# A change to a kernel

A Trainium2 kernel in Tile for eight cores. Each change is traced through the code before it is run; then its result is given, and at the end why.

## The inputs

From the reference program:

~~~python
kernel_name = 'mk_prb_d1_jaxref_r8_3ff0d7'
~~~

The reference program's inputs, by name, type and shape, before any split over the cores:

~~~text
L0_attn_x: bfloat16 [2, 1024, 128]
L0_attn_Wq: bfloat16 [128, 128]
L0_attn_bq: bfloat16 [128]
L0_attn_Wk: bfloat16 [128, 32]
L0_attn_bk: bfloat16 [32]
L0_attn_Wv: bfloat16 [128, 32]
L0_attn_bv: bfloat16 [32]
L0_attn_Wo: bfloat16 [128, 128]
L0_attn_bo: bfloat16 [128]
L0_ffn_Wg: bfloat16 [8, 128]
L0_ffn_W1: bfloat16 [8, 256, 128]
L0_ffn_b1: bfloat16 [8, 256]
L0_ffn_W2: bfloat16 [8, 256, 128]
L0_ffn_b2: bfloat16 [8, 256]
L0_ffn_W3: bfloat16 [8, 128, 256]
L0_ffn_b3: bfloat16 [8, 128]
~~~

## The kernel

This version passes the check below. Lines that stand in the diff are not repeated here, as marked.

~~~python
import math
import numpy as np
import concourse.bass as bass
import concourse.tile as tile
from concourse import mybir
from concourse.libnrt import (
    PhysicalAddress,
    get_dma_mask_from_physical,
    logical_to_physical_core_id,
)
BF = mybir.dt.bfloat16
F32 = mybir.dt.float32
F16 = mybir.dt.float16
U32 = mybir.dt.uint32
AF = mybir.ActivationFunctionType
OP = mybir.AluOpType
EPS = 1e-5
BIG = -30000.0
def input_shard_spec():
    return {"L0_attn_x": ("core_a", None, None)}
def _bf(a):
    import ml_dtypes
    return np.ascontiguousarray(a).astype(ml_dtypes.bfloat16)
def _constants():
    ident = np.eye(128, dtype=np.float32)
    permq = np.zeros((128, 4, 4, 32), np.float32)
    permk = np.zeros((128, 4, 32), np.float32)
    for g in range(4):
        for d in range(8):
            for j in range(4):
                col = (4 * g + j) * 8
                for s, src in enumerate((d, d ^ 1, d, d ^ 1)):
# ... lines 33 to 41 stand in the diff
    blob = np.concatenate(
        [
# ... lines 44 to 51 stand in the diff
    maskt = np.zeros((4, 4, 32, 128), np.float32)
    for c in range(4):
        for n in range(32):
            for p in range(128):
                if p > 4 * n + c:
                    maskt[c, :, n, p] = BIG
    maskt = maskt.reshape(4, 128, 128)
    freq = np.exp(-(np.arange(0, 8, 2, dtype=np.float32) / 8) * np.log(np.float32(10000.0))).astype(np.float32)
    def tables(pos, kind):
        ang = pos[None, :].astype(np.float32) * freq[:, None]
        cos, sin = np.cos(ang), np.sin(ang)
        out = np.zeros((4, 4, 8, len(pos)), np.float32)
        for s in range(4):
            rot = (s % 2 == 1) if kind == "q" else (s >= 2)
            for d in range(8):
                if rot:
                    out[:, s, d] = (-sin if d % 2 == 0 else sin)[d // 2]
                else:
                    out[:, s, d] = cos[d // 2]
# ... lines 71 to 368 stand in the diff
                lg = arm.logical
                r0 = lg - lg % 8
                r = lg % 8
                node = arm.node_id_4
                phys = lambda k: logical_to_physical_core_id(k, node, trn_type="TRN2")
                p0 = PhysicalAddress.from_phys(phys(r0), node_id=node)
                for t in range(2):
                    cc.remote_dma(
                        gath[:, t, r // 4, (r % 4) * 128 : (r % 4) * 128 + 128], fin[:, t, :],
                        remote_sem=recv, pid=p0.pnc, routing_id=p0.rid,
                        dma_engine_mask=get_dma_mask_from_physical(arm.pa.phys, p0.phys),
                    )
                if r == 0:
                    n = sum(bin(get_dma_mask_from_physical(phys(r0 + k), p0.phys)).count("1") for k in range(8))
                    cc.wait_inc(recv, 2 * n, acquire=[gath[:]])
        for t in range(2):
            nc.sync.dma_start(
                out=out[:, 512 * t : 512 * t + 512, :].rearrange("b (p c) d -> p b (c d)", c=4),
                in_=gath[:, t, :, :],
            )
~~~

## The check

Each version is built for the chip and then run in the instruction-level simulator with its race detector on. The run must end, and the outputs must be finite and agree with the reference within bounds. A version can fail by a data race, a semaphore race, a deadlock, NaN or inf, wrong values, a read of memory that it has not written, or a refusal by the build. The simulator fills memory that was never written with NaN and refuses most reads of bytes that still belong to an earlier tile. Tile gives a tile its slot at its first write; tiles of one tag take their slots in the order in which the code first writes them, while other ready work may be reordered; a deadlock over slots is found when the kernel is built. The race detector takes semaphore waits and drains, with what follows from them, as order. Queue order serves between TensorE's matmuls and transposes, except in the row-tile case below; on another engine it does not order a compute instruction's write after an earlier compute instruction's read, whatever the distance. It also counts as data races, when nothing orders them, two engines on one PSUM bank and 32-partition quadrant, reads included; two matmuls from different row tiles of one tiling mode into one bank and quadrant; and two Pool instructions in which different Q7 cores both read or both write the same 16 partitions, the cores being counted from each operand's start partition. A wait on an engine's compute instruction covers its earlier compute instructions. Most reads of SBUF or PSUM bytes last written under another tensor's name are refused, padding included.

## Change 1, to the kernel above

~~~diff
--- before.py
+++ after.py
@@ -33,9 +33,6 @@
                     permq[col + src, j, g, s * 8 + d] = 1.0
             for s, src in enumerate((d, d, d ^ 1, d ^ 1)):
                 permk[g * 8 + src, g, s * 8 + d] = 1.0
-    sel = np.zeros((128, 128), np.float32)
-    for g in range(4):
-        sel[32 * g + 8, 32 * g : 32 * g + 32] = 1.0
     imask = np.zeros((4, 32, 4, 32), np.float32)
     for n in range(32):
         imask[:, n, :, n] = 1.0
@@ -44,8 +41,8 @@
             ident,
             permq.reshape(128, 512),
             permk.reshape(128, 128),
-            sel,
             imask.reshape(128, 128),
+            np.tile(np.arange(8, dtype=np.float32)[None], (128, 1)),
         ],
         axis=1,
     )
@@ -71,298 +68,331 @@
         return out.reshape(128, len(pos))
     csk = tables(np.arange(1024), "k").astype(np.float16)
     csq = np.stack([tables(np.arange(256) * 4 + c, "q") for c in range(4)]).astype(np.float16)
-    iota8 = np.tile(np.arange(8, dtype=np.float32)[None], (128, 1))
-    return _bf(blob), _bf(maskt), csk, csq, iota8
+    return _bf(blob), _bf(maskt), csk, csq
 def kernel(tc: tile.TileContext, ins: dict, outs: list) -> None:
     nc = tc.nc
     A = lambda k: ins["L0_attn_" + k]
     Fn = lambda k: ins["L0_ffn_" + k]
     out = outs[0]
-    blob_d, maskt_d, csk_d, csq_d, iota_d = [nc.inline_tensor(a, name=f"kc{i}") for i, a in enumerate(_constants())]
+    blob_d, maskt_d, csk_d, csq_d = [nc.inline_tensor(a, name=f"kc{i}") for i, a in enumerate(_constants())]
     SC = 1.0 / math.sqrt(8.0)
+    ET = mybir.EngineType
     with (
         tc.sbuf_pool(name="c", bufs=1) as cp,
         tc.sbuf_pool(name="p", bufs=3) as pp,
-        tc.psum_pool(name="sc", bufs=3) as scp,
+        tc.psum_pool(name="sc", bufs=2) as scp,
+        tc.psum_pool(name="v", bufs=2) as vp,
         tc.psum_pool(name="o", bufs=1) as op_,
         tc.psum_pool(name="y", bufs=1) as yp,
         tc.tile_pool(name="d", bufs=1, space=bass.MemoryType.DRAM) as dp,
     ):
         def T(shape, dt, name):
             return cp.tile(shape, dt, name=name)
-        def PS(shape=(128, 2, 512), dt=F32, name="sc"):
+        def S2(name, shape=(128, 2, 512), dt=F32):
             return scp.tile(list(shape), dt, name=name, tag="sc")
+        def S1(name, shape=(128, 512), dt=F32):
+            return vp.tile(list(shape), dt, name=name, tag="v")
+        def mm(o, lhsT, rhs, start, stop):
+            nc.tensor.matmul(o, lhsT, rhs, start=start, stop=stop, skip_group_check=True)
         xq = T([128, 2, 128], BF, "xq")
-        xk = T([128, 8, 128], BF, "xk")
-        blob = T([128, 1024], BF, "blob")
+        xk = T([128, 2, 4, 128], BF, "xk")
+        blob = T([128, 904], BF, "blob")
         maskt = T([128, 128], BF, "maskt")
         csk = T([128, 1024], F16, "csk")
         csq = T([128, 256], F16, "csq")
-        iota8 = T([128, 8], F32, "iota8")
-        vec = T([48, 128], BF, "vec")
+        vec = T([128, 128], BF, "vec")
         wq = T([128, 128], BF, "wq")
         wk = T([128, 32], BF, "wk")
         wv = T([128, 32], BF, "wv")
-        wo = T([128, 4, 128], BF, "wo")
-        bvB = T([128, 32], BF, "bvB")
-        boB = T([128, 128], BF, "boB")
-        b3 = T([16, 2, 128], BF, "b3")
+        wo = T([128, 128], BF, "wo")
+        bcol = T([128, 2], BF, "bcol")
+        rows = T([1, 160], BF, "rows")
+        b3 = T([8, 128], BF, "b3")
         w1t = T([128, 1, 2048], BF, "w1t")
         w2t = T([128, 1, 2048], BF, "w2t")
         w3t = T([128, 2, 1024], BF, "w3t")
-        c_sp = nc.sync.snap(nc.sync.partition_id() % 4) if False else nc.sync.partition_id() % 4
-        x4 = A("x")[0].rearrange("(t p r) d -> p t (r d)", t=2, p=128, r=4)
-        nc.sync.dma_start(out=xq[:], in_=x4[:, :, bass.ds(c_sp * 128, 128)])
-        nc.scalar.dma_start(out=blob[:, 0:768], in_=blob_d[:, 0:768])
-        nc.sync.dma_start(out=xk[:], in_=A("x")[0].rearrange("(k p) d -> p k d", p=128))
-        nc.scalar.dma_start(out=wq[:], in_=A("Wq")[:, :])
-        nc.scalar.dma_start(out=wk[:], in_=A("Wk")[:, :])
-        nc.gpsimd.memset(vec[:], 0.0)
-        nc.gpsimd.dma_start(out=vec[0:16, :], in_=Fn("b1")[:, :].rearrange("e (f p) -> (e f) p", p=128))
-        nc.gpsimd.dma_start(out=vec[16:32, :], in_=Fn("b2")[:, :].rearrange("e (f p) -> (e f) p", p=128))
-        nc.gpsimd.dma_start(out=vec[32:40, :], in_=Fn("Wg")[:, :])
-        nc.gpsimd.dma_start(out=vec[40:41, :], in_=A("bq")[:].rearrange("(o d) -> o d", o=1))
-        nc.gpsimd.dma_start(out=vec[41:42, 0:32], in_=A("bk")[:].rearrange("(o d) -> o d", o=1))
-        nc.sync.dma_start_transpose(out=w1t[:], in_=Fn("W1")[:, :, :].rearrange("e f h -> (e f) h"))
-        nc.sync.dma_start_transpose(out=w2t[:], in_=Fn("W2")[:, :, :].rearrange("e f h -> (e f) h"))
-        nc.scalar.dma_start(out=wv[:], in_=A("Wv")[:, :])
-        nc.sync.dma_start(out=csq[:], in_=csq_d[bass.ds(c_sp, 1), :, :].rearrange("o p n -> p (o n)"))
-        nc.sync.dma_start(out=maskt[:], in_=maskt_d[bass.ds(c_sp, 1), :, :].rearrange("o p n -> p (o n)"))
-        nc.sync.dma_start(out=csk[:], in_=csk_d[:, :])
-        nc.gpsimd.dma_start(out=iota8[:], in_=iota_d[:, :])
-        nc.gpsimd.dma_start(out=blob[:, 768:1024], in_=blob_d[:, 768:1024])
-        nc.gpsimd.dma_start(out=bvB[:], in_=A("bv")[:].partition_broadcast(128))
-        nc.gpsimd.dma_start(out=boB[:], in_=A("bo")[:].partition_broadcast(128))
-        nc.gpsimd.memset(b3[:], 0.0)
-        for t in range(2):
-            nc.gpsimd.dma_start(out=b3[8 * t : 8 * t + 8, t, :], in_=Fn("b3")[:, :])
-        nc.gpsimd.memset(wo[:], 0.0)
-        for g in range(4):
-            nc.gpsimd.dma_start(
-                out=wo[32 * g : 32 * g + 8, :, :],
-                in_=A("Wo")[32 * g : 32 * g + 32, :].rearrange("(j d) c -> d j c", d=8),
-            )
-        nc.sync.dma_start_transpose(out=w3t[:], in_=Fn("W3")[:, :, :].rearrange("e h f -> (e h) f"))
+        wz = T([128, 512], BF, "wz")
+        mhalf = T([128, 4], F32, "mhalf")
+        ones = T([1, 128], BF, "ones")
+        vaug = T([128, 8, 4, 9], BF, "vaug")
+        gath = T([128, 2, 2, 512], BF, "gath")
+        PD = {(i, gp): T([128, 8, 128], BF, f"PD{i}{gp}") for i in (1, 2, 3) for gp in range(2)}
         ident = blob[:, 0:128]
         permq = blob[:, 128:640]
         permk = blob[0:32, 640:768]
-        sel = blob[:, 768:896]
-        imask = blob[:, 896:1024]
-        gath = T([128, 2, 2, 512], BF, "gath")
-        nc.gpsimd.memset(gath[:], 0.0)
-        vaug = T([128, 8, 4, 32], BF, "vaug")
-        nc.gpsimd.memset(vaug[:], 0.0)
-        nc.gpsimd.memset(vaug[:, :, :, 8:9], 1.0)
-        mhalf = T([128, 8], F32, "mhalf")
-        nc.gpsimd.memset(mhalf[:], -0.5)
-        pw = PS((128, 2, 512), BF, "pw")
-        nc.tensor.transpose(pw[:, 0, 0:128], wq[:], ident)
-        nc.tensor.transpose(pw[0:32, 0, 128:256], wk[:], ident)
-        nc.tensor.transpose(pw[:, 0, 256:304], vec[:], ident[0:48, 0:48])
-        wT = T([128, 128], BF, "wT")
-        wkT = T([32, 128], BF, "wkT")
-        vT = T([128, 48], F32, "vT")
-        vTb = T([128, 16], BF, "vTb")
-        nc.scalar.copy(wT[:], pw[:, 0, 0:128])
-        nc.scalar.copy(wkT[:], pw[0:32, 0, 128:256])
-        nc.vector.tensor_copy(vT[:], pw[:, 0, 256:304])
-        nc.vector.tensor_copy(vTb[:], pw[:, 0, 288:304])
-        wgT = vTb[:, 0:8]
-        pw2 = PS(name="pw2")
-        nc.tensor.matmul(pw2[:, 0, :], wT[:], permq, start=True, stop=True)
-        nc.tensor.matmul(pw2[:, 1, 0:128], wkT[:], permk, start=True, stop=True)
-        wqA = T([128, 4, 128], BF, "wqA")
-        wkA = T([128, 128], BF, "wkA")
-        nc.scalar.copy(wqA[:], pw2[:, 0, :].rearrange("p (j c) -> p j c", j=4))
-        nc.scalar.copy(wkA[:], pw2[:, 1, 0:128])
-        pb = PS(name="pb")
-        for j in range(4):
-            nc.tensor.matmul(pb[:, 0, j : j + 1], permq[:, j * 128 : j * 128 + 128], vTb[:, 8:9], start=(j == 0), stop=(j == 3), skip_group_check=True)
-        nc.tensor.matmul(pb[:, 1, 0:1], permk, vTb[0:32, 9:10], start=True, stop=True)
-        bA = T([128, 5], F32, "bA")
-        nc.vector.tensor_copy(bA[:, 0:4], pb[:, 0, 0:4])
-        nc.vector.tensor_copy(bA[:, 4:5], pb[:, 1, 0:1])
-        def layernorm(x, n, name, hi, lo=None):
-            st = T([128, n, 6], F32, name + "st")
-            mv = T([128, n, 2], F32, name + "mv")
-            ve = T([128, n], F32, name + "ve")
-            rs = T([128, n], F32, name + "rs")
-            for i in range(n):
-                nc.vector.bn_stats(st[:, i, :], x[:, i, :])
-                nc.vector.bn_aggr(mv[:, i, :], st[:, i, :])
-            nc.gpsimd.tensor_scalar(ve[:], mv[:, :, 1], EPS, None, OP.add)
-            nc.gpsimd.tensor_tensor(rs[:], ve[:], mhalf[:, 0:n], OP.pow)
-            for i in range(n):
-                if lo is None:
-                    nc.vector.tensor_scalar(hi[:, i, :], x[:, i, :], mv[:, i, 0:1], rs[:, i : i + 1], OP.subtract, OP.mult)
-                else:
-                    xf = T([128, 128], F32, name + f"f{i}")
-                    nc.vector.tensor_scalar(xf[:], x[:, i, :], mv[:, i, 0:1], rs[:, i : i + 1], OP.subtract, OP.mult)
-                    nc.vector.tensor_copy(hi[:, i, :], xf[:])
-                    nc.gpsimd.tensor_tensor(lo[:, i, :], xf[:], hi[:, i, :], OP.subtract)
-        xqn = T([128, 2, 128], BF, "xqn")
-        xql = T([128, 2, 128], BF, "xql")
-        layernorm(xq, 2, "q", xqn, xql)
-        pt = PS((128, 2, 1024), BF, "pt")
-        for t in range(2):
-            nc.tensor.transpose(pt[:, 0, t * 128 : t * 128 + 128], xqn[:, t, :], ident)
-        xqT = T([128, 2, 256], BF, "xqT")
-        nc.scalar.copy(xqT[:, 0, :], pt[:, 0, 0:256])
-        for t in range(2):
-            nc.tensor.transpose(pt[:, 1, t * 128 : t * 128 + 128], xql[:, t, :], ident)
-        nc.scalar.copy(xqT[:, 1, :], pt[:, 1, 0:256])
-        xkn = T([128, 8, 128], BF, "xkn")
-        layernorm(xk, 8, "k", xkn)
-        pq = PS((128, 4, 256), F32, "pq")
-        for j in range(4):
-            nc.tensor.matmul(pq[:, j, :], wqA[:, j, :], xqT[:, 0, :], start=(j % 2 == 0), stop=(j % 2 == 1), skip_group_check=True)
-        qA = T([128, 4, 256], BF, "qA")
-        for j in range(4):
-            nc.vector.scalar_tensor_tensor(qA[:, j, :], pq[:, j, :], bA[:, j : j + 1], csq[:], OP.add, OP.mult)
-        pg = PS(name="pg")
-        for t in range(2):
-            for k in range(2):
-                nc.tensor.matmul(pg[:, 0, 8 * t : 8 * t + 8], xqT[:, k, t * 128 : t * 128 + 128], wgT, start=(t == 0 and k == 0), stop=(t == 1 and k == 1), skip_group_check=True)
-        gout = T([128, 16], F32, "gout")
-        nc.vector.tensor_copy(gout[:], pg[:, 0, 0:16])
-        top = T([128, 2, 8], F32, "top")
-        tix = T([128, 2, 8], U32, "tix")
-        tif = T([128, 2, 2], F32, "tif")
-        th = T([128, 2], F32, "th")
-        wts = T([128, 2, 2], F32, "wts")
-        comb = T([128, 2, 8], F32, "comb")
-        cmb2 = T([128, 2, 8], F32, "cmb2")
-        combb = T([128, 16], BF, "combb")
-        for t in range(2):
-            nc.vector.max(top[:, t, :], gout[:, 8 * t : 8 * t + 8])
-            nc.vector.max_index(tix[:, t, :], top[:, t, :], gout[:, 8 * t : 8 * t + 8])
-        nc.vector.tensor_copy(tif[:], tix[:, :, 0:2])
-        df = T([128, 2], F32, "df")
-        nc.vector.tensor_tensor(df[:], top[:, :, 0], top[:, :, 1], OP.subtract)
-        nc.scalar.activation(th[:], df[:], AF.Tanh, scale=0.5)
-        nc.vector.tensor_scalar(wts[:, :, 0], th[:], 0.5, 0.5, OP.mult, OP.add)
-        nc.vector.tensor_scalar(wts[:, :, 1], th[:], -0.5, 0.5, OP.mult, OP.add)
-        for t in range(2):
-            nc.vector.tensor_scalar(comb[:, t, :], iota8[:], tif[:, t, 0:1], wts[:, t, 0:1], OP.is_equal, OP.mult)
-            nc.vector.tensor_scalar(cmb2[:, t, :], iota8[:], tif[:, t, 1:2], wts[:, t, 1:2], OP.is_equal, OP.mult)
-        nc.vector.tensor_tensor(combb[:].rearrange("p (t e) -> p t e", t=2), comb[:], cmb2[:], OP.add)
-        pc = PS((16, 2, 1024), BF, "pc")
-        nc.tensor.transpose(pc[:, 0, 0:128], combb[:], ident)
-        combT = T([16, 128], BF, "combT")
-        nc.vector.tensor_copy(combT[:], pc[:, 0, 0:128])
-        comb_d = dp.tile([16, 128], BF, name="comb_d")
-        nc.sync.dma_start(out=comb_d[:], in_=combT[:])
-        combB = T([128, 16, 128], BF, "combB")
-        nc.sync.dma_start(out=combB[:], in_=comb_d[:].rearrange("a b -> (a b)").partition_broadcast(128))
-        hT = T([128, 8, 2, 256], BF, "hT")
-        sT = T([128, 8, 2, 256], BF, "sT")
-        for e in range(8):
-            pe = PS(name="pe")
-            for half, w in ((0, w1t), (1, w2t)):
+        imask = blob[:, 768:896]
+        iota8 = blob[:, 896:904]
+        with tc.manual_schedule(engines={ET.PE, ET.Activation, ET.DVE, ET.Pool, ET.SP}):
+            nc.vector.memset(vec[:], 0.0)
+            nc.vector.memset(wz[:], 0.0)
+            nc.vector.memset(ones[:], 1.0)
+            nc.vector.memset(mhalf[:], -0.5)
+            c_ac = nc.scalar.partition_id() % 4
+            x4 = A("x")[0].rearrange("(t p r) d -> p t (r d)", t=2, p=128, r=4)
+            nc.scalar.dma_start(out=xq[:], in_=x4[:, :, bass.ds(c_ac * 128, 128)])
+            nc.gpsimd.dma_start(out=blob[:], in_=blob_d[:, :])
+            nc.sync.dma_start_transpose(out=w1t[:], in_=Fn("W1")[:, :, :].rearrange("e f h -> (e f) h"))
+            nc.scalar.dma_start(out=wq[:], in_=A("Wq")[:, :])
+            for t in range(2):
+                nc.scalar.dma_start(out=xk[:, t].rearrange("p r d -> p (r d)"), in_=x4[:, t, :])
+            nc.gpsimd.dma_start(out=vec[0:16, :], in_=Fn("b1")[:, :].rearrange("e (f p) -> (e f) p", p=128))
+            nc.gpsimd.dma_start(out=wk[:], in_=A("Wk")[:, :])
+            nc.gpsimd.dma_start(out=bcol[:, 0:1], in_=A("bq")[:].rearrange("(d o) -> d o", o=1))
+            nc.scalar.dma_start(out=csq[:], in_=csq_d[bass.ds(c_ac, 1), :, :].rearrange("o p n -> p (o n)"))
+            nc.gpsimd.dma_start(out=vec[32:40, :], in_=Fn("Wg")[:, :])
+            nc.scalar.dma_start(out=csk[:], in_=csk_d[:, :])
+            nc.gpsimd.dma_start(out=bcol[0:32, 1:2], in_=A("bk")[:].rearrange("(d o) -> d o", o=1))
+            nc.scalar.dma_start(out=wv[:], in_=A("Wv")[:, :])
+            nc.scalar.dma_start(out=maskt[:], in_=maskt_d[bass.ds(c_ac, 1), :, :].rearrange("o p n -> p (o n)"))
+            nc.sync.dma_start_transpose(out=w2t[:], in_=Fn("W2")[:, :, :].rearrange("e f h -> (e f) h"))
+            nc.sync.dma_start_transpose(out=w3t[:], in_=Fn("W3")[:, :, :].rearrange("e h f -> (e h) f"))
+            nc.sync.dma_start(out=wo[:], in_=A("Wo")[:, :])
+            nc.sync.dma_start(out=rows[:, 32:160], in_=A("bo")[:].rearrange("(o d) -> o d", o=1))
+            nc.sync.dma_start(out=b3[:], in_=Fn("b3")[:, :])
+            scr = T([1, 2], F32, "scr")
+            nc.vector.memset(scr[:], 0.0)
+            nc.scalar.activation(scr[:, 0:1], scr[:, 1:2], AF.Silu)
+            warm = op_.tile([128, 512], F32, name="warm", tag="o")
+            for i in range(9):
+                mm(warm[:], wz[:, 0:128], wz[:], True, True)
+            def ln_stats(x, n, name):
+                st = T([128, n, 6], F32, name + "st")
+                mv = T([128, n, 2], F32, name + "mv")
+                rs = T([128, n], F32, name + "rs")
+                for i in range(n):
+                    nc.vector.bn_stats(st[:, i, :], x[:, i, :])
+                for i in range(n):
+                    nc.vector.bn_aggr(mv[:, i, :], st[:, i, :])
+                ve = T([128, n], F32, name + "ve")
+                nc.vector.tensor_scalar(ve[:], mv[:, :, 1], EPS, None, OP.add)
+                nc.gpsimd.tensor_tensor(rs[:], ve[:], mhalf[:, 0:n], OP.pow)
+                return mv, rs
+            def ln_apply(dst, x, mv, rs, i):
+                nc.vector.tensor_scalar(dst, x[:, i, :], mv[:, i, 0:1], rs[:, i : i + 1], OP.subtract, OP.mult)
+            xqn = T([128, 2, 128], BF, "xqn")
+            xqf = T([128, 2, 128], F32, "xqf")
+            xql = T([128, 2, 128], BF, "xql")
+            xkn = T([128, 2, 4, 128], BF, "xkn")
+            qmv, qrs = ln_stats(xq, 2, "q")
+            nc.gpsimd.dma_start(out=vec[16:32, :], in_=Fn("b2")[:, :].rearrange("e (f p) -> (e f) p", p=128))
+            nc.gpsimd.dma_start(out=rows[:, 0:32], in_=A("bv")[:].rearrange("(o d) -> o d", o=1))
+            pw = S1("pw", (128, 1024), BF)
+            nc.tensor.transpose(pw[:, 0:128], wq[:], ident)
+            nc.tensor.transpose(pw[0:32, 128:256], wk[:], ident)
+            wT = T([128, 128], BF, "wT")
+            wkT = T([32, 128], BF, "wkT")
+            nc.scalar.copy(wT[:], pw[:, 0:128])
+            nc.scalar.copy(wkT[:], pw[0:32, 128:256])
+            pw2 = S2("pw2")
+            mm(pw2[:, 0, :], wT[:], permq, True, True)
+            mm(pw2[:, 1, 0:128], wkT[:], permk, True, True)
+            wqA = T([128, 512], BF, "wqA")
+            wkA = T([128, 128], BF, "wkA")
+            nc.scalar.copy(wqA[:], pw2[:, 0, :])
+            nc.scalar.copy(wkA[:], pw2[:, 1, 0:128])
+            for t in range(2):
+                ln_apply(xqn[:, t, :], xq, qmv, qrs, t)
+            kmv0, krs0 = ln_stats(xk[:, 0], 4, "k0")
+            pt = S1("pt", (128, 1024), BF)
+            for t in range(2):
+                nc.tensor.transpose(pt[:, t * 128 : t * 128 + 128], xqn[:, t, :], ident)
+            xqT = T([128, 256], BF, "xqT")
+            nc.scalar.copy(xqT[:], pt[:, 0:256])
+            sT = T([128, 8, 512], BF, "sT")
+            hT = T([128, 8, 512], BF, "hT")
+            h2 = T([128, 8, 512], BF, "h2")
+            def expert_mm(o, e, w, k):
+                mm(o, vec[:], ident[:, 16 * k + 2 * e : 16 * k + 2 * e + 2].unsqueeze(2).broadcast_to([128, 2, 256]), True, False)
                 for f in range(2):
-                    nc.tensor.matmul(
-                        pe[:, half, f * 256 : f * 256 + 256],
-                        w[:, 0, (e * 2 + f) * 128 : (e * 2 + f + 1) * 128],
-                        xqT[:, 0, :],
-                        start=(f == 0), stop=(f == 1), skip_group_check=True,
-                    )
-            for f in range(2):
-                nc.scalar.activation(sT[:, e, f, :], pe[:, 0, f * 256 : f * 256 + 256], AF.Silu, bias=vT[:, e * 2 + f : e * 2 + f + 1])
-                nc.vector.scalar_tensor_tensor(hT[:, e, f, :], pe[:, 1, f * 256 : f * 256 + 256], vT[:, 16 + e * 2 + f : 17 + e * 2 + f], sT[:, e, f, :], OP.add, OP.mult)
-        ptk = PS((128, 2, 1024), BF, "ptk")
-        for i in range(8):
-            nc.tensor.transpose(ptk[:, i // 4, (i % 4) * 128 : (i % 4) * 128 + 128], xkn[:, i, :], ident)
-        xkT = T([128, 1024], BF, "xkT")
-        nc.vector.tensor_copy(xkT[:, 0:512], ptk[:, 0, 0:512])
-        nc.vector.tensor_copy(xkT[:, 512:1024], ptk[:, 1, 0:512])
-        pk = PS(name="pk")
-        kA = T([128, 1024], BF, "kA")
-        for h in range(2):
-            nc.tensor.matmul(pk[:, h, :], wkA[:], xkT[:, h * 512 : h * 512 + 512], start=True, stop=True)
-            nc.vector.scalar_tensor_tensor(kA[:, h * 512 : h * 512 + 512], pk[:, h, :], bA[:, 4:5], csk[:, h * 512 : h * 512 + 512], OP.add, OP.mult)
-        pv = PS(name="pv")
-        for i in range(8):
-            nc.tensor.matmul(pv[:, 0, i * 32 : i * 32 + 32], xkT[:, i * 128 : i * 128 + 128], wv[:], start=(i == 0), stop=(i == 7), skip_group_check=True)
-        for i in range(8):
-            nc.vector.tensor_tensor(
-                vaug[:, i, :, 0:8],
-                pv[:, 0, i * 32 : i * 32 + 32].rearrange("p (g d) -> p g d", g=4),
-                bvB[:].rearrange("p (g d) -> p g d", g=4),
-                OP.add,
-            )
-        xres = T([128, 2, 128], F32, "xres")
-        for t in range(2):
-            nc.gpsimd.tensor_tensor(xres[:, t, :], xq[:, t, :], boB[:], OP.add)
-        h2 = T([128, 8, 2, 256], BF, "h2")
-        y = yp.tile([128, 2, 128], F32, name="y")
-        for e in range(8):
-            for f in range(2):
+                    mm(o[:, f * 256 : f * 256 + 256], w[:, 0, (2 * e + f) * 128 : (2 * e + f + 1) * 128], xqT[:], False, f == 1)
+            def gate(i):
+                g = S2("g")
+                for k in range(2):
+                    expert_mm(g[:, k, :], 2 * i + k, w1t, 0)
+                nc.scalar.activation(sT[:, 2 * i : 2 * i + 2, :], g[:], AF.Silu)
+            qA = T([128, 4, 256], BF, "qA")
+            kA = T([128, 1024], BF, "kA")
+            xkT = T([128, 1024], BF, "xkT")
+            def q_proj(t):
+                pq = S1("pq", (128, 4, 128))
+                for j in range(4):
+                    mm(pq[:, j, :], wqA[:, j * 128 : j * 128 + 128], xqT[:, t * 128 : t * 128 + 128], j == 0, False)
+                for j in range(4):
+                    mm(pq[:, j, :], permq[:, j * 128 : j * 128 + 128], bcol[:, 0:1].broadcast_to([128, 128]), False, j == 3)
+                nc.vector.tensor_tensor(
+                    qA[:, :, t * 128 : t * 128 + 128], pq[:],
+                    csq[:, t * 128 : t * 128 + 128].unsqueeze(1).broadcast_to([128, 4, 128]), OP.mult,
+                )
+            def k_trans(t):
+                pk = S1("pkt", (128, 4, 256), BF)
+                for r in range(4):
+                    nc.tensor.transpose(pk[:, r, 0:128], xkn[:, t, r, :], ident)
+                nc.vector.tensor_copy(
+                    xkT[:, t * 512 : t * 512 + 512].rearrange("p (n r) -> p r n", r=4), pk[:, :, 0:128]
+                )
+            def k_proj(t):
+                pk = S1("pk")
+                sl = slice(t * 512, t * 512 + 512)
+                mm(pk[:], permk, bcol[0:32, 1:2].broadcast_to([32, 512]), True, False)
+                mm(pk[:], wkA[:], xkT[:, sl], False, True)
+                nc.vector.tensor_tensor(kA[:, sl], pk[:], csk[:, sl], OP.mult)
+            def v_proj(t):
+                pv = S1("pv", (128, 4, 4, 8))
+                mm(pv[:], ones[:], rows[:, 0:32].unsqueeze(1).broadcast_to([1, 4, 32]), True, False)
+                for i in range(4):
+                    mm(pv[:, i, :, :], xkT[:, (4 * t + i) * 128 : (4 * t + i + 1) * 128], wv[:], False, i == 3)
+                nc.vector.tensor_copy(vaug[:, 4 * t : 4 * t + 4, :, 0:8], pv[:])
+            gate(0)
+            q_proj(0)
+            for i in range(4):
+                ln_apply(xkn[:, 0, i, :], xk[:, 0], kmv0, krs0, i)
+            gate(1)
+            k_trans(0)
+            k_proj(0)
+            gate(2)
+            v_proj(0)
+            gate(3)
+            nc.vector.memset(vaug[:, :, :, 8:9], 1.0)
+            for (i, gp), tl in PD.items():
+                nc.gpsimd.memset(tl[:, :, 0 : 32 * i], 0.0)
+            for t in range(2):
+                ln_apply(xqf[:, t, :], xq, qmv, qrs, t)
+            nc.gpsimd.tensor_tensor(xql[:], xqf[:], xqn[:], OP.subtract)
+            gout = T([128, 16], F32, "gout")
+            top = T([128, 2, 8], F32, "top")
+            tix = T([128, 2, 8], U32, "tix")
+            tif = T([128, 2, 2], F32, "tif")
+            ex = T([128, 2], F32, "ex")
+            df = T([128, 2], F32, "df")
+            wts = T([128, 2, 2], F32, "wts")
+            comb = T([128, 2, 8], F32, "comb")
+            cmb2 = T([128, 2, 8], F32, "cmb2")
+            combb = T([128, 16], BF, "combb")
+            xqTl = T([128, 256], BF, "xqTl")
+            wgT = T([128, 8], BF, "wgT")
+            combT = T([8, 2, 128], BF, "combT")
+            comb_d = dp.tile([8, 256], BF, name="comb_d")
+            combB = T([128, 8, 256], BF, "combB")
+            def route1():
+                pl = S1("pl", (128, 1024), BF)
+                for t in range(2):
+                    nc.tensor.transpose(pl[:, t * 128 : t * 128 + 128], xql[:, t, :], ident)
+                nc.tensor.transpose(pl[:, 256:264], vec[32:40, :], ident[32:40, 32:40])
+                nc.vector.tensor_copy(xqTl[:], pl[:, 0:256])
+                nc.vector.tensor_copy(wgT[:], pl[:, 256:264])
+            def route2():
+                pg = S1("pg")
+                for t in range(2):
+                    for k, xx in enumerate((xqT, xqTl)):
+                        mm(pg[:, 8 * t : 8 * t + 8], xx[:, t * 128 : t * 128 + 128], wgT[:], t == 0 and k == 0, t == 1 and k == 1)
+                nc.vector.tensor_copy(gout[:], pg[:, 0:16])
+                for t in range(2):
+                    nc.vector.max(top[:, t, :], gout[:, 8 * t : 8 * t + 8])
+                    nc.vector.max_index(tix[:, t, :], top[:, t, :], gout[:, 8 * t : 8 * t + 8])
+                nc.vector.tensor_copy(tif[:], tix[:, :, 0:2])
+                nc.vector.tensor_tensor(df[:], top[:, :, 1], top[:, :, 0], OP.subtract)
+                nc.scalar.activation(ex[:], df[:], AF.Exp)
+            def route3():
+                nc.vector.tensor_scalar(df[:], ex[:], 1.0, None, OP.add)
+                nc.vector.reciprocal(wts[:, :, 0], df[:])
+                nc.vector.tensor_tensor(wts[:, :, 1], wts[:, :, 0], ex[:], OP.mult)
+                for t in range(2):
+                    nc.vector.tensor_scalar(comb[:, t, :], iota8, tif[:, t, 0:1], wts[:, t, 0:1], OP.is_equal, OP.mult)
+                    nc.vector.tensor_scalar(cmb2[:, t, :], iota8, tif[:, t, 1:2], wts[:, t, 1:2], OP.is_equal, OP.mult)
+                nc.vector.tensor_tensor(combb[:].rearrange("p (t e) -> p t e", t=2), comb[:], cmb2[:], OP.add)
+                pc = S1("pc", (8, 4, 256), BF)
+                for t in range(2):
+                    nc.tensor.transpose(pc[:, t, 0:128], combb[:, 8 * t : 8 * t + 8], ident)
+                nc.vector.tensor_copy(combT[:], pc[:, 0:2, 0:128])
+                nc.sync.dma_start(out=comb_d[:], in_=combT[:].rearrange("e t n -> e (t n)"))
+                nc.sync.dma_start(out=combB[:].rearrange("p e n -> p (e n)"), in_=comb_d[:].rearrange("a b -> (a b)").partition_broadcast(128))
+            def k_ln1():
+                mv, rs = ln_stats(xk[:, 1], 4, "k1")
+                for i in range(4):
+                    ln_apply(xkn[:, 1, i, :], xk[:, 1], mv, rs, i)
+            def value(e):
+                v = S1("vv")
+                expert_mm(v[:], e, w2t, 1)
+                nc.vector.tensor_tensor(hT[:, e, :], v[:], sT[:, e, :], OP.mult)
                 nc.gpsimd.tensor_tensor(
-                    h2[:, e, f, :].rearrange("p (t n) -> p t n", t=2),
-                    hT[:, e, f, :].rearrange("p (t n) -> p t n", t=2),
-                    combB[:].rearrange("p (t e) n -> p t e n", t=2)[:, :, e, :],
+                    h2[:, e, :].rearrange("p (f n) -> p f n", f=2),
+                    hT[:, e, :].rearrange("p (f n) -> p f n", f=2),
+                    combB[:, e, :].unsqueeze(1).broadcast_to([128, 2, 256]),
                     OP.mult,
                 )
-        def moe_out(e):
-            for f in range(2):
-                for t in range(2):
-                    nc.tensor.matmul(
-                        y[:, t, :], h2[:, e, f, t * 128 : t * 128 + 128], w3t[:, f, e * 128 : e * 128 + 128],
-                        start=(e == 0 and f == 0 and t == 0), stop=False, skip_group_check=True,
-                    )
-        qT = qA
-        fin = T([128, 2, 128], BF, "fin")
-        for t in range(2):
-            O = op_.tile([128, 4, 128], F32, name="O")
-            nk = 4 * t + 4
-            for kb in range(nk):
-                q0 = max(0, 32 * (kb - 4 * t))
-                w = 128 - q0
-                for gp in range(2):
-                    s = PS((128, 2, 4, 128), F32, "s")
-                    diag = kb >= 4 * t
+            y = yp.tile([128, 2, 128], F32, name="y")
+            def y_bias():
+                for t in range(2):
+                    mm(y[:, t, :], ones[:], rows[:, 32:160], t == 0, False)
+                for t in range(2):
+                    mm(y[:, t, :], combT[:, t, :], b3[:], False, False)
+            def down(e):
+                for f in range(2):
+                    for t in range(2):
+                        mm(y[:, t, :], h2[:, e, f * 256 + t * 128 : f * 256 + t * 128 + 128], w3t[:, f, e * 128 : e * 128 + 128], False, False)
+            O = op_.tile([128, 2, 16, 9], F32, name="O", tag="o")
+            at = T([128, 2, 16, 8], BF, "at")
+            rc = T([128, 2, 16], F32, "rc")
+            atT = T([128, 2, 128], BF, "atT")
+            fin = T([128, 2, 128], BF, "fin")
+            rounds = [(t, kb, gp) for t in range(2) for kb in range(4 * t + 4) for gp in range(2)]
+            scores = {}
+            def qk(i):
+                t, kb, gp = rounds[i]
+                d = kb - 4 * t
+                q0 = max(0, 32 * d)
+                s = S2("s", (128, 2, 4, 128))
+                for gl in range(2):
+                    r = 32 * (2 * gp + gl)
+                    mm(s[:, gl, :, q0:], kA[r : r + 32, kb * 128 : kb * 128 + 128], qA[r : r + 32, :, t * 128 + q0 : t * 128 + 128], True, d < 0)
+                if d >= 0:
                     for gl in range(2):
                         r = 32 * (2 * gp + gl)
-                        nc.tensor.matmul(
-                            s[:, gl, :, q0:], kA[r : r + 32, kb * 128 : kb * 128 + 128],
-                            qA[r : r + 32, :, t * 128 + q0 : t * 128 + 128],
-                            start=True, stop=not diag, skip_group_check=True,
-                        )
-                    if diag:
-                        for gl in range(2):
-                            r = 32 * (2 * gp + gl)
-                            nc.tensor.matmul(
-                                s[:, gl, :, q0 : q0 + 32], maskt[r : r + 32, :],
-                                imask[r : r + 32, :].rearrange("p (j n) -> p j n", j=4),
-                                start=False, stop=True, skip_group_check=True,
-                            )
-                    P = pp.tile([128, 8, 128], BF, name="P", tag=f"P{gp}")
-                    nc.scalar.activation(P[:, :, q0:], s[:].rearrange("p a b c -> p (a b) c")[:, :, q0:], AF.Exp, scale=SC)
-                    for gl in range(2):
-                        g = 2 * gp + gl
-                        nc.tensor.matmul(
-                            O[32 * g : 32 * g + 32, :, q0:], vaug[:, kb, g, :],
-                            P[:, 4 * gl : 4 * gl + 4, q0:],
-                            start=(kb == 0), stop=(kb == nk - 1), skip_group_check=True,
-                        )
-                if t == 1:
-                    moe_out(kb)
-            Ob = T([128, 512], BF, f"Ob{t}")
-            nc.vector.tensor_copy(Ob[:], O[:].rearrange("p j n -> p (j n)"))
-            bc = PS(name="bc")
-            nc.tensor.matmul(bc[:, 0, :], sel, Ob[:], start=True, stop=True)
-            rc = T([128, 512], F32, f"rc{t}")
-            nc.vector.reciprocal(rc[:], bc[:, 0, :])
-            at = T([128, 4, 128], BF, f"at{t}")
-            nc.vector.tensor_tensor(at[:].rearrange("p j n -> p (j n)"), O[:].rearrange("p j n -> p (j n)"), rc[:], OP.mult)
-            if t == 0:
-                at0 = at
-        for t in range(2):
-            a_ = at0 if t == 0 else at
-            for j in range(4):
-                nc.tensor.matmul(y[:, t, :], a_[:, j, :], wo[:, j, :], start=False, stop=False, skip_group_check=True)
-            nc.tensor.matmul(y[:, t, :], combT[:], b3[:, t, :], start=False, stop=True, skip_group_check=True)
-            nc.vector.tensor_tensor(fin[:, t, :], y[:, t, :], xres[:, t, :], OP.add)
+                        mm(s[:, gl, :, q0 : q0 + 32], maskt[r : r + 32, :], imask[r : r + 32, :].rearrange("p (j n) -> p j n", j=4), False, True)
+                scores[i] = s
+            def exp_(i):
+                t, kb, gp = rounds[i]
+                d = kb - 4 * t
+                q0 = max(0, 32 * d)
+                P = PD[(d, gp)] if d >= 1 else pp.tile([128, 8, 128], BF, name="P", tag="P")
+                nc.scalar.activation(P[:, :, q0:], scores.pop(i)[:].rearrange("p a b c -> p (a b) c")[:, :, q0:], AF.Exp, scale=SC)
+                return P
+            def pvm(i, P):
+                t, kb, gp = rounds[i]
+                for hl in range(8):
+                    g = 2 * gp + hl // 4
+                    mm(O[:, t, 8 * gp + hl, :], P[:, hl, :], vaug[:, kb, g, :], i == 0 and hl == 0, kb == 4 * t + 3)
+            def norm(t):
+                nc.vector.reciprocal(rc[:, t, :], O[:, t, :, 8])
+                nc.vector.tensor_tensor(at[:, t], O[:, t, :, 0:8], rc[:, t, :].unsqueeze(2).broadcast_to([128, 16, 8]), OP.mult)
+            def proj(t):
+                pa = S1("pa", (128, 1024), BF)
+                nc.tensor.transpose(pa[:, 0:128], at[:, t].rearrange("p h d -> p (h d)"), ident)
+                nc.vector.tensor_copy(atT[:, t, :], pa[:, 0:128])
+                mm(y[:, t, :], atT[:, t, :], wo[:], False, True)
+                nc.vector.tensor_tensor(fin[:, t, :], y[:, t, :], xq[:, t, :], OP.add)
+            extra = {
+                0: [route1], 1: [route2], 2: [route3], 3: [k_ln1], 4: [lambda: k_trans(1)],
+                5: [lambda: k_proj(1)], 6: [lambda: v_proj(1)], 7: [lambda: q_proj(1)],
+                9: [lambda: value(0), y_bias], 10: [lambda: value(1)], 11: [lambda: value(2), lambda: norm(0)],
+                12: [lambda: value(3)], 13: [lambda: value(4), lambda: down(0)], 14: [lambda: value(5), lambda: down(1)],
+                15: [lambda: value(6), lambda: down(2)], 16: [lambda: value(7), lambda: down(3)], 18: [lambda: down(4)],
+                20: [lambda: down(5)], 21: [lambda: down(6)], 22: [lambda: down(7)],
+            }
+            qk(0)
+            qk(1)
+            nr = len(rounds)
+            for i in range(nr):
+                P = exp_(i)
+                if i + 2 < nr:
+                    qk(i + 2)
+                pvm(i, P)
+                for fn in extra.get(i, ()):
+                    fn()
+            norm(1)
+            for t in range(2):
+                proj(t)
+            nc.gpsimd.memset(gath[:], 0.0)
         with tc.collective(replica_groups=[list(range(8))], shared_outs=[gath[:]], sems=1) as cc:
             (recv,) = cc.sems
             for arm in tc.SwitchCoreId([mybir.EngineType.Pool], n=256):
~~~

### Trace

1. Hunks in order.
- Constants: `sel` goes; the blob becomes 128+512+128+128+8 = 904 columns, with iota at 896:904.
- Pools: `sc` 2 slots of 2 banks, `v` 2 of 1, `o` 1, `y` 1.
- Tiles: `vec` [128,128], `bcol`, `rows`, `vaug` nine wide, six `PD` tiles, `xk` [128,2,4,128].
- Body: everything before the collective moves into `manual_schedule` on five engines. Biases move into matmuls, PV is transposed (queries on partitions), attention rounds interleave with experts through `extra`, and `gath` is zeroed last.

2. PSUM space. 2·2 + 2·1 + 1 + 1 = 8 banks, exactly the eight that the Trainium skill gives per partition. `warm` and `O` share tag `o`; `O` needs 2·16·9·4 = 1152 B. `pq`, `pkt` and `pc` are each 2048 B. It fits. SBUF: PD 12 KiB, hT/sT/h2 24, weights 12, combB and gath 8; far below the limit.

3. Can slots deadlock under a fixed order? `sc` is first written by pw2, g0..g3, s0, s1, s2. The loop does `P = exp_(i)`, then `qk(i + 2)`, then `pvm(i, P)`. s2 takes the slot of s0, whose only reader, exp_(0), is already issued on ScalarE; s23 likewise follows exp_(21). Each `v` tile has its reader written before the second next `v` tile: pw (two scalar copies), pt (`nc.scalar.copy(xqT[:], ...)`), then pq, pkt, pk, pv and so on. `warm` is last touched before `O`. Every wait points backward in one program order, so no cycle appears.

4. Is all of `vec` written before `expert_mm` reads it at K=128? The DVE memset covers 128 rows; DMAs fill 0:16, 32:40 and later 16:32, all before `gate(0)`. Row 16k+2e+f is selected by `ident[:, 16 * k + 2 * e : ...]`, which matches "(e f) p" in b1 and b2. The Pool b2 DMA sits behind the q `pow`, which needs only DVE statistics of xq. Rows 40:128 are zero, so no NaN enters.

5. Other first reads. `bcol[:,1:2]` is filled on rows 0:32 and read there only. `rows` 0:32 comes from Pool and 32:160 from SP. `b3`, `wo`, `csq`, `csk` and `maskt` are loaded above. `mhalf` has four columns and n is 2 or 4. `vaug` column 8 is set by `nc.vector.memset(vaug[:, :, :, 8:9], 1.0)` before round 0; columns 0:8 of blocks 4..7 come from `v_proj(1)` at i=6. Their first use is round t=1, kb=4, that is i = 8+8 = 16. `qk` for kb=4 is issued at i=14, while `k_proj(1)` runs at 5. qA for t=1 comes from `q_proj(1)` at i=7, but qk(8) is issued inside i=6. Is that a read before the write?

6. Following step 5's question: `rounds` holds t=0 for kb 0..3 and gp 0..1, so indices 0..7; index 8 is (1,0,0). At trip i=6 the code runs exp_(6), then `if i + 2 < nr: qk(i + 2)`, so qk(8). That matmul reads `qA[r : r + 32, :, t * 128 + q0 : t * 128 + 128]` with t=1, hence qA columns 128:256.

7. Who writes qA[:, :, 128:256]? Only `q_proj(t)` does, through `qA[:, :, t * 128 : t * 128 + 128]`. `gate(0)` is followed by `q_proj(0)`, which fills 0:128. The t=1 call is in `extra`: `7: [lambda: q_proj(1)]`. The extras of trip 7 run after `qk(9)` of that same trip. So qk(8) (trip 6) and qk(9) (trip 7) are both written before q_proj(1).

8. Could the scheduler move q_proj(1) ahead? The dependency is taken from program order: the later DVE write becomes a write after read, so it waits for qk(8) and qk(9). The manual schedule keeps PE order too. Does another tile previously own these bytes, making them finite? qA is a fresh tile in the bufs=1 pool; its columns 128:256 have no writer before. The simulator holds NaN or refuses the read there. Off-by-one recheck: nk for t=0 is `4 * t + 4` = 4, two gp each gives 8 rounds, last index 7; qk(8) is indeed t=1. The earlier calls qk(0) and qk(1) and trips 0..5 reach qk(7) only. The finding stands.

9. How does it show? The matmul of qk(8) takes an operand never written. Under the stated check this is a read of unwritten memory; if it were only carried as NaN, exp_(8) would put NaN into P and O[:, 1]. The refusal at the operand would come first.

10. Remaining places, briefly.
- kA for t=1: kb=4 starts at index 16, issued at trip 14; k_trans(1) at 4 and k_proj(1) at 5 precede it.
- Row tiles: gl=0 and gl=1 write different banks of `s` (4·128·4 = 2048 B each); mask matmuls keep the same rows r and bank. `pl` mixes K=128 with a K=8 transpose at row 32, a different tiling mode.
- `O`: one start at i=0, hl=0 clears the bank; other columns find clear bits and overwrite, as the Trainium skill states for PSUM groups on disjoint columns. norm(0) at i=11 shares the bank with t=1 writes, but it is the same tile, so Tile orders them.
- `PD`: 0:32i zeroed on Pool, the rest by exp; reuse at t=1 waits for PE.
- `y`: start only on the first bias matmul; combT comes from route3 at i=2.
- Key order: token 4n+r goes back in place through "p (n r) -> p r n". The mask agrees.
- `gath` is zeroed before the collective that shares it.

11. Weighing. No cycle, bank clash or illegal operand was found. The one fault is certain on every schedule: qk(8) reads the t=1 half of qA one trip before q_proj(1) writes it. A read of never-written memory is forecast; NaN in scores is the nearest alternative form of the same fault.

Verdict before the run: it reads memory that it has not written, or goes out of bounds (chance of passing: 4 in 100).

### Result

The version read memory that it had not written, or went out of bounds.

~~~text
concourse.bass_interp.WorkerFailure: Worker process crashed during simulation: 1 (exit code 1), 2 (exit code 1), 3 (exit code 1), 4 (exit code 1), 5 (exit code 1), 6 (exit code 1), 7 (exit code 1), 8 (exit code 1)
Worker 1 raised RuntimeError: Attempt to read data for sbuf tensor qA_237 (id: 55) accessed memory that's uninitialized
(The other workers' errors are in this exception's `raised`, and on stderr.)
~~~

## Trying a fix

Step 7 found it: the message's sbuf tensor `qA_237` (id: 55) on worker 1 is `qA`, read by qk(8) before q_proj(1) has filled columns 128:256. Among the extras, the call must stand in those of trip 5 or earlier; trip 6 would still be late.

~~~diff
--- before.py
+++ after.py
@@ -374,5 +374,5 @@
             extra = {
                 0: [route1], 1: [route2], 2: [route3], 3: [k_ln1], 4: [lambda: k_trans(1)],
-                5: [lambda: k_proj(1)], 6: [lambda: v_proj(1)], 7: [lambda: q_proj(1)],
+                5: [lambda: k_proj(1), lambda: q_proj(1)], 6: [lambda: v_proj(1)],
                 9: [lambda: value(0), y_bias], 10: [lambda: value(1)], 11: [lambda: value(2), lambda: norm(0)],
                 12: [lambda: value(3)], 13: [lambda: value(4), lambda: down(0)], 14: [lambda: value(5), lambda: down(1)],
~~~

The extras of trip 5 end before trip 6 writes qk(8), so both halves of `qA` are written before their reads. The `v` tag keeps two slots, and each tile is evacuated on VectorE before its slot returns, so no cycle and no extra bank arises. The keys and values of blocks 4..7 still precede trips 14 and 16. What remains is a fault hidden in the later rounds, the combine or the collective. Chance of passing: 85 in 100.

The patched version passed the check.

The run confirms that `q_proj(1)` in trip 5 is early enough and that no second fault stops the check; it was not run on a chip. The patch cures the fault, since each half of `qA` is now written before any round reads it. One sentence above was too broad: `pw` and `pt` also take the `v` tag, and ScalarE evacuates them (`nc.scalar.copy`), not VectorE; the slots still return in order. It gives up only the placing of that projection in trip 7. A call right after `gate(3)`, before the rounds begin, would also do.

## Why change 1 failed

The deciding rule is that a matmul (not a transpose) may not take an SBUF operand which nothing has written; it comes from the check. Tile takes dependencies from code order, so a write that the code places later can only wait for the earlier reads and cannot supply them.

Before the change the loop over `j` filled every `qA[:, j, :]` over all 256 columns ahead of attention, so no round could come too early.

A chip would be harmed (not run): two unmasked rounds would multiply leftover SBUF bytes.

The trace in hindsight. Steps 6 and 7 decided it, and step 8's recount of 8 rounds for t=0 holds.

The result settles step 9's choice: the simulator refused the read itself, before any NaN was reported. The patched version keeps everything passed in steps 2 to 4 and 10, apart from one `v` tile made earlier, and passes; that supports those closings for the check (build and simulator) only.

To carry over. When a change interleaves producer steps with a software-pipelined loop, compare each producer's trip with the trip in which its consumer is issued: with a lookahead of two, data for round 8 must be written before the `qk` call of trip 6.
